# Synchronisation pass over the fused attention and channel-mix kernel: waits between Vector-engine instructions, a separate semaphore for the last output, and a new order in the Vector prologue

A Trainium2 kernel in raw Bass, reviewed for correctness before it was run.

## The reference

~~~python
import numpy as np
import jax
import jax.numpy as jnp
def _softmax(x, axis=-1):
    return jax.nn.softmax(x, axis=axis)
def _gelu(x):
    return jax.nn.gelu(x, approximate=True)
def _silu(x):
    return jax.nn.silu(x)
def _sigmoid(x):
    return jax.nn.sigmoid(x)
def _layernorm(x, axis=-1, eps=1e-05):
    m = jnp.mean(x, axis=axis, keepdims=True)
    v = jnp.var(x, axis=axis, keepdims=True)
    return (x - m) / jnp.sqrt(v + eps)
def _scatter_add(tgt, idx, src, axis=0):
    return tgt.at[idx].add(src)
def _segment_sum(src, seg, n):
    return jax.ops.segment_sum(src, seg, n)
kernel_name = 'mk_seq_preln_d1_jaxref_r4_57722a'
def setup_inputs(seed: int=0):
    np.random.seed(seed)
    _w = jnp.asarray
    def _L0_attn_setup():
        import jax, jax.numpy as jnp
        import numpy as np
        HIDDEN, KEY_DIM, VALUE_DIM = (256, 256, 256)
        BATCH, SEQ = (8, 512)
        key = jax.random.key(seed)
        ks = jax.random.split(key, 9)
        s = lambda fan_in: 1.0 / np.sqrt(fan_in)
        return {'y_all': jax.random.normal(ks[0], (BATCH, SEQ, HIDDEN), dtype=jnp.float32), 'Wq': jax.random.uniform(ks[1], (HIDDEN, KEY_DIM), jnp.float32, -s(HIDDEN), s(HIDDEN)), 'bq': jax.random.uniform(ks[2], (KEY_DIM,), jnp.float32, -s(HIDDEN), s(HIDDEN)), 'Wk': jax.random.uniform(ks[3], (HIDDEN, KEY_DIM), jnp.float32, -s(HIDDEN), s(HIDDEN)), 'bk': jax.random.uniform(ks[4], (KEY_DIM,), jnp.float32, -s(HIDDEN), s(HIDDEN)), 'Wv': jax.random.uniform(ks[5], (HIDDEN, VALUE_DIM), jnp.float32, -s(HIDDEN), s(HIDDEN)), 'bv': jax.random.uniform(ks[6], (VALUE_DIM,), jnp.float32, -s(HIDDEN), s(HIDDEN)), 'Wo': jax.random.uniform(ks[7], (VALUE_DIM, HIDDEN), jnp.float32, -s(VALUE_DIM), s(VALUE_DIM)), 'bo': jax.random.uniform(ks[8], (HIDDEN,), jnp.float32, -s(VALUE_DIM), s(VALUE_DIM))}
    _L0_attn_in = _L0_attn_setup()
    def _L0_ffn_setup():
        import jax, jax.numpy as jnp
        import numpy as np
        DIM = 256
        def _reference_tuple_inner(x, W_r, W_k, W_v, mu_r, mu_k):
            B, T, C = x.shape
            x_prev = jnp.concatenate([jnp.zeros((B, 1, C), x.dtype), x[:, :-1, :]], axis=1)
            xr = mu_r * x + (1.0 - mu_r) * x_prev
            xk = mu_k * x + (1.0 - mu_k) * x_prev
            r = jax.nn.sigmoid(jnp.einsum('btc,dc->btd', xr, W_r))
            k = jnp.einsum('btc,dc->btd', xk, W_k)
            k_act = jnp.square(jax.nn.relu(k))
            out = r * jnp.einsum('btc,dc->btd', k_act, W_v)
            new_state = x[:, -1, :]
            return (out, new_state)
        key = jax.random.key(seed)
        ks = jax.random.split(key, 6)
        B, T, C = (8, 512, DIM)
        x = jax.random.normal(ks[0], (B, T, C), dtype=jnp.float32)
        s = 1.0 / np.sqrt(C)
        W_r = jax.random.uniform(ks[1], (C, C), jnp.float32, -s, s)
        W_k = jax.random.uniform(ks[2], (C, C), jnp.float32, -s, s)
        W_v = jax.random.uniform(ks[3], (C, C), jnp.float32, -s, s)
        mu_r = jax.random.uniform(ks[4], (C,), jnp.float32)
        mu_k = jax.random.uniform(ks[5], (C,), jnp.float32)
        return {'x': x, 'W_r': W_r, 'W_k': W_k, 'W_v': W_v, 'mu_r': mu_r, 'mu_k': mu_k}
    _L0_ffn_in = _L0_ffn_setup()
    _d = {'L0_attn_y_all': _L0_attn_in['y_all'], 'L0_attn_Wq': _L0_attn_in['Wq'], 'L0_attn_bq': _L0_attn_in['bq'], 'L0_attn_Wk': _L0_attn_in['Wk'], 'L0_attn_bk': _L0_attn_in['bk'], 'L0_attn_Wv': _L0_attn_in['Wv'], 'L0_attn_bv': _L0_attn_in['bv'], 'L0_attn_Wo': _L0_attn_in['Wo'], 'L0_attn_bo': _L0_attn_in['bo'], 'L0_ffn_W_r': _L0_ffn_in['W_r'], 'L0_ffn_W_k': _L0_ffn_in['W_k'], 'L0_ffn_W_v': _L0_ffn_in['W_v'], 'L0_ffn_mu_r': _L0_ffn_in['mu_r'], 'L0_ffn_mu_k': _L0_ffn_in['mu_k']}
    _x0 = _d['L0_attn_y_all']
    _d['L0_attn_y_all'] = jax.random.normal(jax.random.fold_in(jax.random.key(seed), 1), (2, 2048, 256), dtype=_x0.dtype)
    del _x0
    return _d
def reference(L0_attn_y_all, L0_attn_Wq, L0_attn_bq, L0_attn_Wk, L0_attn_bk, L0_attn_Wv, L0_attn_bv, L0_attn_Wo, L0_attn_bo, L0_ffn_W_r, L0_ffn_W_k, L0_ffn_W_v, L0_ffn_mu_r, L0_ffn_mu_k):
    def _L0_attn_ref(y_all, Wq, bq, Wk, bk, Wv, bv, Wo, bo):
        import jax, jax.numpy as jnp
        import numpy as np
        HIDDEN, KEY_DIM, VALUE_DIM = (256, 256, 256)
        BATCH, SEQ = (8, 512)
        B, T, H = y_all.shape
        dk = Wq.shape[1]
        q = (y_all @ Wq + bq) / jnp.sqrt(jnp.asarray(dk, y_all.dtype))
        k = y_all @ Wk + bk
        v = y_all @ Wv + bv
        scores = jnp.einsum('bid,bjd->bij', q, k)
        causal = jnp.tril(jnp.ones((T, T), dtype=bool))
        scores = jnp.where(causal, scores, -jnp.inf)
        weights = jax.nn.softmax(scores, axis=-1)
        ctx = jnp.einsum('bij,bjd->bid', weights, v)
        return ctx @ Wo + bo
    def _L0_ffn_ref(x, W_r, W_k, W_v, mu_r, mu_k):
        import jax, jax.numpy as jnp
        import numpy as np
        DIM = 256
        def _reference_tuple_inner(x, W_r, W_k, W_v, mu_r, mu_k):
            B, T, C = x.shape
            x_prev = jnp.concatenate([jnp.zeros((B, 1, C), x.dtype), x[:, :-1, :]], axis=1)
            xr = mu_r * x + (1.0 - mu_r) * x_prev
            xk = mu_k * x + (1.0 - mu_k) * x_prev
            r = jax.nn.sigmoid(jnp.einsum('btc,dc->btd', xr, W_r))
            k = jnp.einsum('btc,dc->btd', xk, W_k)
            k_act = jnp.square(jax.nn.relu(k))
            out = r * jnp.einsum('btc,dc->btd', k_act, W_v)
            new_state = x[:, -1, :]
            return (out, new_state)
        return _reference_tuple_inner(x, W_r, W_k, W_v, mu_r, mu_k)[0]
    x = L0_attn_y_all
    x = x + _L0_attn_ref(_layernorm(x, axis=-1), L0_attn_Wq, L0_attn_bq, L0_attn_Wk, L0_attn_bk, L0_attn_Wv, L0_attn_bv, L0_attn_Wo, L0_attn_bo)
    x = x + _L0_ffn_ref(_layernorm(x, axis=-1), L0_ffn_W_r, L0_ffn_W_k, L0_ffn_W_v, L0_ffn_mu_r, L0_ffn_mu_k)
    return x
_drawn_inputs = setup_inputs
def setup_inputs(seed=0):
    import zlib
    import numpy as np
    out = dict(_drawn_inputs(seed))
    spreads = {}
    factors = {'L0_attn_Wq': 6.078,
     'L0_attn_bq': 8.0,
     'L0_attn_Wk': 6.06,
     'L0_attn_bk': 64.0,
     'L0_ffn_W_r': 3.164,
     'L0_ffn_mu_r': 6.373,
     'L0_attn_bv': 2.752}
    for name, (base, spread) in spreads.items():
        noise = np.random.default_rng([zlib.crc32(name.encode()), seed]).standard_normal(out[name].shape)
        drawn = base * np.exp(spread * noise) if base else spread * noise
        out[name] = jnp.asarray(drawn.astype(out[name].dtype))
    for name, factor in factors.items():
        out[name] = (out[name] * factor).astype(out[name].dtype)
    return out
~~~

## The kernel before

This version failed with a data race:

~~~text
RaceCondition: Single-core race (core 0)
WRITE(scratch) without proper synchronization with prior op WRITE(scratch) which is DVE instruction #28, but this WRITE is only synchronized with DVE instructions through #26.
Prior Instruction I-1328 : DVE TENSOR_TENSOR_REDUCE wait:S[xhat_ready]>=4 out=[dt.float32@scratch_set:[[256, 128], [1, 256]], dt.float32@e_col_set:[[4, 128], [1, 1]]] in=[dt.float32@xhat_set:[[1024, 128], [1, 256]], dt.float32@we_row_set:[[256, 128], [1, 256]], 0, 1] isa_opcode=174 verify=True op_name=TENSOR_TENSOR_REDUCE rd1_en=True subdim=0 shape=CustomDveShape.TTSS imm2=0.0 row=1 perf_max=0 stateful=False 
Current Instruction I-1329 : DVE TENSOR_TENSOR_REDUCE out=[dt.float32@scratch_set:[[256, 128], [1, 256]], dt.float32@e_col_set+1:[[4, 128], [1, 1]]] in=[dt.float32@xhat_set+256:[[1024, 128], [1, 256]], dt.float32@we_row_set:[[256, 128], [1, 256]], 0, 1] isa_opcode=174 verify=True op_name=TENSOR_TENSOR_REDUCE rd1_en=True subdim=0 shape=CustomDveShape.TTSS imm2=0.0 row=1 perf_max=0 stateful=False 
~~~

~~~python
import concourse.bass as bass
from concourse import mybir
from contextlib import ExitStack
def attention_channel_mix_block(nc, y, wq, bq, wk, bk, wv, bv, wo, bo, w_r, w_k, w_v, mu_r, mu_k, out):
    f32, f32r, bf16 = mybir.dt.float32, mybir.dt.float32r, mybir.dt.bfloat16
    ALU, ACT = mybir.AluOpType, mybir.ActivationFunctionType
    B, T, C = y.shape
    P = 128
    KC = C // P
    TG = 4
    GW = TG * P
    GB = T // GW
    NG = B * GB
    NX = 4
    NT = 2
    SCALE = float(C) ** -0.5
    MASKED = 1.0e30
    LARGEST = 3.0e38
    FFN_SCALE = (1.0, 1.0, 0.5)
    EPS = 1e-5
    STEPS = [(G, c, p) for G in range(NG - 1) for c in range(G % GB + 1) for p in range(TG)]
    STEPS += [(NG - 1, c, p) for p0 in range(0, TG, 2) for c in range(GB) for p in (p0, p0 + 1)]
    NS = len(STEPS)
    FIRST = [sum(TG * (g % GB + 1) for g in range(G)) for G in range(NG + 1)]
    def diagonal(s):
        return 0 <= s < NS and STEPS[s][1] == STEPS[s][0] % GB
    def width(s):
        return (STEPS[s][2] + 1) * P if diagonal(s) else GW
    def chunk_free(G):
        g = G % GB
        return FIRST[G - g - 1] + TG * (g + 1)
    JOBS = [(G, 0, TG) for G in range(NG - 1)] + [(NG - 1, 0, TG // 2), (NG - 1, TG // 2, TG // 2)]
    LAST = len(JOBS) - 1
    def span(J):
        return slice(JOBS[J][1] * P, (JOBS[J][1] + JOBS[J][2]) * P)
    def pair(J, i):
        return (JOBS[J][0] * TG + JOBS[J][1]) // 2 + i
    XT_AT = {1: (-1, -1), 2: (7, 7), 3: (19, 19), 4: (28, 28), 5: (38, 38), 6: (46, 47), 7: (59, 60)}
    KT_AT = {1: (0, 1), 2: (8, 10), 3: (21, 22), 4: (30, 31), 5: (39, 40), 6: (53, 55), 7: (61, 63)}
    V_AT = {1: (2, 3), 2: (11, 12), 3: (24, 25), 4: (34, 35), 5: (41, 43), 6: (56, 57), 7: (67, 68)}
    E_AT = {1: 4, 2: 15, 3: 27, 4: 36, 5: 44, 6: 57, 7: 65}
    HT_AT = [6, 14, 26, 42, 48, 54, 66, 74, NS + 1]
    KK_AT = [(9, 9), (17, 17), (29, 29), (45, 45), (51, 51), (58, 58), (69, 69), (77, 77), (NS + 3, NS + 3)]
    RR_AT = [(10, 11), (18, 20), (30, 31), (46, 47), (52, 52), (59, 60), (70, 71), (79,), (NS + 4,)]
    FF_AT = [(12, 13), (22, 23), (32, 33), (49, 50), (55, 56), (62, 64), (72, 73), (NS,), (NS + 5,)]
    END = NS + 6
    def stages(s):
        out_ = []
        for J, at in enumerate(HT_AT):
            out_ += [("hT", J, h) for h in range(KC) if s == at]
            out_ += [("mix", J, KC * (s - at - 1) + h) for h in range(KC) if s in (at + 1, at + 2)]
        for name, table in (("kk", KK_AT), ("rr", RR_AT), ("ff", FF_AT)):
            for J, at in enumerate(table):
                out_ += [(name, J, i) for i in range(len(at)) if at[i] == s]
        for name, table in (("xT", XT_AT), ("kT", KT_AT), ("v", V_AT)):
            for G, at in table.items():
                out_ += [(name, G, h) for h in range(2) if at[h] == s]
        for G, at in E_AT.items():
            out_ += [("dot", G, t) for t in range(TG) if s == at - 1]
            out_ += [("e", G, 0)] if s == at else []
        for G, at in XT_AT.items():
            if G > 1:
                out_ += [("stats", G, t) for t in range(TG) if s == at[0] - 4]
                out_ += [("apply", G, t) for t in range(TG) if s == at[0] - 2 + t // 2]
        return out_
    SLOTS = range(-2, END)
    STAGES = {s: stages(s) for s in SLOTS}
    ON_PE = ("xT", "kT", "v", "e", "hT", "kk", "rr", "ff")
    USES = [("xT", 0, 0), ("xT", 0, 1), ("kT", 0, 0), ("kT", 0, 1), ("e", 0, 0), ("v", 0, 0), ("v", 0, 1)]
    USES += [u for s in SLOTS for u in STAGES[s] if u[0] in ON_PE]
    y_t = y.rearrange("b (n p) c -> p (b n) c", p=P)
    out_t = out.rearrange("b (n p) c -> p (b n) c", p=P)
    ctx = ExitStack()
    with ctx:
        def sb(name, shape, dt=f32):
            return ctx.enter_context(nc.sbuf_tensor(name, shape, dt))
        def sem(name):
            return ctx.enter_context(nc.semaphore(name))
        x_in = sb("x_in", [P, NX, TG, C])
        xhat = sb("xhat", [P, TG, C])
        o_sum = sb("o_sum", [P, TG, C])
        h_row = sb("h_row", [P, TG, C])
        gate = sb("gate", [P, TG, C])
        xT_hi, xT_lo = sb("xT_hi", [P, NT, KC, GW], f32r), sb("xT_lo", [P, NT, KC, GW], f32r)
        kT_hi, kT_lo = sb("kT_hi", [P, KC, T], f32r), sb("kT_lo", [P, KC, T], f32r)
        v_hi, v_lo = sb("v_hi", [P, T // P, C], f32r), sb("v_lo", [P, T // P, C], f32r)
        e_row = sb("e_row", [P, T])
        prob = sb("prob", [P, 2, GW])
        pT_hi, pT_lo = sb("pT_hi", [P, 2, GW], f32r), sb("pT_lo", [P, 2, GW], f32r)
        hT = sb("hT", [P, KC, GW + 1])
        mix = sb("mix", [P, 2 * KC, GW])
        mix_hi, mix_lo = sb("mix_hi", [P, 2 * KC, GW], f32r), sb("mix_lo", [P, 2 * KC, GW], f32r)
        act_hi, act_lo = sb("act_hi", [P, KC, GW], f32r), sb("act_lo", [P, KC, GW], f32r)
        act = mix[:, 0:KC, :]
        wkq_hi, wkq_lo = sb("wkq_hi", [P, KC, C], f32r), sb("wkq_lo", [P, KC, C], f32r)
        wvo_hi, wvo_lo = sb("wvo_hi", [P, KC, C], f32r), sb("wvo_lo", [P, KC, C], f32r)
        we_row = sb("we_row", [P, C])
        ffn_hi, ffn_lo = sb("ffn_hi", [P, 3, KC, C], f32r), sb("ffn_lo", [P, 3, KC, C], f32r)
        cols = sb("cols", [P, 7, KC])
        BQ, BK, BV, MU_R, MU_K, OM_R, OM_K = range(7)
        bkq = sb("bkq", [P, KC])
        e_const = sb("e_const", [P, 1])
        e_col = sb("e_col", [P, TG])
        scratch = sb("scratch", [P, C])
        b_out = sb("b_out", [P, C])
        ident = sb("ident", [P, P])
        ident_b, mask_b = sb("ident_b", [P, P], bf16), sb("mask_b", [P, P], bf16)
        minus_half = sb("minus_half", [P, TG])
        stats = sb("stats", [P, TG, 6])
        mean_var = sb("mean_var", [P, TG, 2])
        var_eps = sb("var_eps", [P, TG])
        rstd = sb("rstd", [P, TG])
        stats2 = sb("stats2", [P, TG, 6])
        mean_var2 = sb("mean_var2", [P, TG, 2])
        var_eps2 = sb("var_eps2", [P, TG])
        rstd2 = sb("rstd2", [P, TG])
        neg_max = sb("neg_max", [P, 2, TG])
        alpha = sb("alpha", [P, 2, TG])
        row_sum = sb("row_sum", [P, TG])
        part_sum = sb("part_sum", [P, 2, TG])
        inv_sum = sb("inv_sum", [P, TG])
        raw_k, raw_q = h_row[:, 0:2, :], h_row[:, 2:4, :]
        raw_v, raw_o = o_sum[:, 0:2, :], o_sum[:, 2:4, :]
        raw_ffn = mix[:, 0:3, :].rearrange("p m (k c) -> p m k c", k=KC)
        wkT, wqT = [prob[:, i, :].rearrange("p (k c) -> p k c", k=KC) for i in range(2)]
        wvT = hT[:, 0, 0:GW].rearrange("p (k c) -> p k c", k=KC)
        bo_rows = gate[:, 0, :]
        mask_f = gate[:, 1, 0:P]
        bank_s, bank_p, bank_o, bank_g = [
            [ctx.enter_context(nc.psum_tensor(f"{n}{i}", [P, GW], f32)) for i in range(2)] for n in ("S", "PT", "O", "G")]
        ffn_bank = (bank_p[0], bank_p[1], bank_o[0])
        def bank_of(*use):
            return bank_g[USES.index(use) % 2]
        x_loaded = [sem(f"x_loaded{i}") for i in range(NX)]
        (wkq_loaded, wvo_loaded, bo_loaded, col_loaded, ffn_loaded, stored, const_ready, fold_ready, fold_moved, fold_split,
         bias_ready, ffn_ready, ffn_high, ffn_split, om_ready, row_ready, stat1, var1_ready, eps1_ready, rstd1_ready, xhat_ready, xb_ready,
         xT_ready, xT_high, xT_split, kT_ready, kT_high, kT_split, v_ready, v_high, v_split, dotted,
         e_ready, e_copied, s_ready, s_used, exp_done, pT_ready, pT_high,
         pT_split, sum_done, inv_ready, o_ready, o_added, x1_ready, stat2, var2_ready, eps2_ready, rstd2_ready,
         h_ready, hT_ready, mu_done, prev_ready, mixed, mix_high, mix_split, k_ready, k_relu,
         squared, act_high, act_split, r_ready, gate_ready, ff_ready, ff_used, out_ready) = [sem(n) for n in (
            "wkq_loaded wvo_loaded bo_loaded col_loaded ffn_loaded stored const_ready fold_ready fold_moved fold_split "
            "bias_ready ffn_ready ffn_high ffn_split om_ready row_ready stat1 var1_ready eps1_ready rstd1_ready xhat_ready xb_ready "
            "xT_ready xT_high xT_split kT_ready kT_high kT_split v_ready v_high v_split dotted "
            "e_ready e_copied s_ready s_used exp_done pT_ready pT_high "
            "pT_split sum_done inv_ready o_ready o_added x1_ready stat2 var2_ready eps2_ready rstd2_ready "
            "h_ready hT_ready mu_done prev_ready mixed mix_high mix_split k_ready k_relu "
            "squared act_high act_split r_ready gate_ready ff_ready ff_used out_ready").split()]
        block = ctx.enter_context(nc.Block())
        def halves(w):
            return w.rearrange("(k p) c -> p k c", p=P)
        @block.sync
        def _(sp):
            def load(G):
                sp.dma_start(x_in[:, G % NX], y_t[:, G * TG:(G + 1) * TG, :]).then_inc(x_loaded[G % NX], 16)
            sp.dma_start(raw_k, halves(wk)).then_inc(wkq_loaded, 16)
            sp.dma_start(raw_q, halves(wq)).then_inc(wkq_loaded, 16)
            load(0)
            sp.dma_start(raw_v, halves(wv)).then_inc(wvo_loaded, 16)
            sp.dma_start(raw_o, halves(wo)).then_inc(wvo_loaded, 16)
            sp.dma_start(bo_rows, bo.rearrange("(a c) -> a c", a=1).to_broadcast([P, C])).then_inc(bo_loaded, 16)
            load(1)
            for i, w in enumerate((w_k, w_r, w_v)):
                sp.dma_start(raw_ffn[:, i], halves(w)).then_inc(ffn_loaded, 16)
            for G in range(2, NX):
                load(G)
            for G in range(NG):
                for i in range(2):
                    sp.wait_ge(out_ready, 2 * G + i + 1)
                    if i == 1 and G + NX < NG:
                        load(G + NX)
                    t = G * TG + 2 * i
                    sp.dma_start(out_t[:, t:t + 2, :], gate[:, 2 * i:2 * i + 2, :]).then_inc(stored, 16)
            sp.wait_ge(stored, 32 * NG)
        @block.gpsimd
        def _(pool):
            g = nc.gpsimd
            g.memset(ident[:], 0.0).then_inc(const_ready, 1)
            g.memset(minus_half[:], -0.5).then_inc(const_ready, 1)
            g.memset(mask_f, 0.0).then_inc(const_ready, 1)
            pool.wait_ge(const_ready, 3)
            g.affine_select(out=ident[:], in_=ident[:], compare_op=ALU.not_equal, fill=1.0, base=0,
                            pattern=[[-1, P]], channel_multiplier=1).then_inc(const_ready, 1)
            g.affine_select(out=mask_f, in_=mask_f, compare_op=ALU.is_ge, fill=MASKED, base=0,
                            pattern=[[-1, P]], channel_multiplier=1).then_inc(const_ready, 1)
            pool.wait_ge(const_ready, 5)
            g.tensor_copy(ident_b[:], ident[:]).then_inc(const_ready, 1)
            g.tensor_copy(mask_b[:], mask_f).then_inc(const_ready, 1)
            def rsqrt(mv, ve, rs, ready, eps_done, done, count, tiles):
                pool.wait_ge(ready, count)
                g.tensor_scalar(ve[:, tiles], mv[:, tiles, 1], EPS, None, ALU.add).then_inc(eps_done, 1)
                pool.wait_ge(eps_done, count)
                g.tensor_tensor(rs[:, tiles], ve[:, tiles], minus_half[:, tiles], ALU.pow).then_inc(done, 1)
            def rsqrt1(G):
                rsqrt(mean_var, var_eps, rstd, var1_ready, eps1_ready, rstd1_ready, G + 1, slice(0, TG))
            def rsqrt2(G, p):
                rsqrt(mean_var2, var_eps2, rstd2, var2_ready, eps2_ready, rstd2_ready, TG * G + p + 1, slice(p, p + 1))
            def add_bias(G, i):
                pool.wait_ge(xhat_ready, TG * G + 2 * i + 2)
                if G == 0 and i == 0:
                    pool.wait_ge(bias_ready, 1)
                for t in range(2 * i, 2 * i + 2):
                    last = g.tensor_tensor(x_in[:, G % NX, t, :], x_in[:, G % NX, t, :], b_out[:], ALU.add)
                last.then_inc(xb_ready, 1)
            def mix_low(J, j):
                r = span(J)
                pool.wait_ge(mix_high, 2 * KC * J + j + 1)
                g.tensor_tensor(mix_lo[:, j, r], mix[:, j, r], mix_hi[:, j, r].bitcast(f32), ALU.subtract).then_inc(mix_split, 1)
            def act_low(J, h):
                r = span(J)
                pool.wait_ge(act_high, KC * J + h + 1)
                g.tensor_tensor(act_lo[:, h, r], act[:, h, r], act_hi[:, h, r].bitcast(f32), ALU.subtract).then_inc(act_split, 1)
            def add_x1(J, i):
                pool.wait_ge(ff_used, pair(J, i) + 1)
                t = JOBS[J][1] + 2 * i
                g.tensor_tensor(gate[:, t:t + 2, :], gate[:, t:t + 2, :], x_in[:, JOBS[J][0] % NX, t:t + 2, :], ALU.add)\
                    .then_inc(out_ready, 1)
            rsqrt1(0)
            rsqrt1(1)
            for G in range(2):
                add_bias(G, 0)
                add_bias(G, 1)
            for s in SLOTS:
                if diagonal(s - 1):
                    rsqrt2(STEPS[s - 1][0], STEPS[s - 1][2])
                for stage, n, i in STAGES[s]:
                    if stage == "stats" and i == TG - 1:
                        rsqrt1(n)
                    elif stage == "apply" and i % 2:
                        add_bias(n, i // 2)
                    elif stage == "mix" and n < LAST:
                        mix_low(n, i)
                    elif stage == "kk" and n < LAST:
                        act_low(n, i)
                    elif stage == "ff" and n < LAST:
                        add_x1(n, i)
        @block.scalar
        def _(sc):
            a = nc.scalar
            with nc.allow_non_contiguous_dma(reason="vectors of 256 numbers, once"):
                for i, vec in enumerate((bq, bk, bv, mu_r, mu_k)):
                    sc.dma_start(cols[:, i, :], vec.rearrange("(k p) -> p k", p=P)).then_inc(col_loaded, 16)
            for i, (dst, src) in enumerate(((wkT, bank_p[0]), (wqT, bank_p[1]), (wvT, bank_s[0]))):
                sc.wait_ge(fold_ready, i + 1)
                a.activation(dst, src[:].rearrange("p (k c) -> p k c", k=KC), ACT.Copy).then_inc(fold_moved, 1)
            def high(dst, src, done, **kw):
                a.activation(dst, src, ACT.Copy, **kw).then_inc(done, 1)
            def pairs(bank):
                return bank[:].rearrange("p (t c) -> p t c", c=C)
            def xT_part(G, h):
                sc.wait_ge(xT_ready, KC * G + h + 1)
                if G >= NT and h == 0:
                    sc.wait_ge(s_ready, FIRST[G - NT + 1])
                high(xT_hi[:, G % NT, h], bank_of("xT", G, h)[:], xT_high)
            def kT_part(G, h):
                sc.wait_ge(kT_ready, KC * G + h + 1)
                if G == 0 and h == 0:
                    sc.wait_ge(fold_split, 3)
                if G >= GB and h == 0:
                    sc.wait_ge(s_ready, chunk_free(G))
                g0 = (G % GB) * GW
                a.activation(kT_hi[:, h, g0:g0 + GW], bank_of("kT", G, h)[:], ACT.Identity, bias=bkq[:, h:h + 1])\
                    .then_inc(kT_high, 1)
            def v_part(G, i):
                sc.wait_ge(v_ready, 2 * G + i + 1)
                if G >= GB and i == 0:
                    sc.wait_ge(o_ready, chunk_free(G))
                t = (G % GB) * TG + 2 * i
                high(v_hi[:, t:t + 2, :], pairs(bank_of("v", G, i)), v_high)
            def e_part(G):
                sc.wait_ge(e_ready, G + 1)
                if G >= GB:
                    sc.wait_ge(s_used, chunk_free(G))
                g0 = (G % GB) * GW
                a.activation(e_row[:, g0:g0 + GW], bank_of("e", G, 0)[:], ACT.Identity, bias=e_const[:, 0:1]).then_inc(e_copied, 1)
            def exps(s):
                G, c, p = STEPS[s]
                w = width(s)
                sc.wait_ge(s_used, s + 1)
                total = row_sum[:, p:p + 1] if c == 0 else part_sum[:, c % 2, p:p + 1]
                if c > 0:
                    a.activation(alpha[:, c % 2, p:p + 1], neg_max[:, (c - 1) % 2, p:p + 1], ACT.Exp,
                                 bias=neg_max[:, c % 2, p:p + 1], scale=-1.0)
                a.activation(prob[:, s % 2, 0:w], prob[:, s % 2, 0:w], ACT.Exp, bias=neg_max[:, c % 2, p:p + 1], scale=-1.0,
                             accum_out=total).then_inc(exp_done, 1)
            def pT_part(s):
                w = width(s)
                sc.wait_ge(pT_ready, s + 1)
                high(pT_hi[:, s % 2, 0:w], bank_p[s % 2][:, 0:w], pT_high)
            def hT_part(J, h):
                G, r = JOBS[J][0], span(J)
                sc.wait_ge(hT_ready, KC * J + h + 1)
                if J > 0 and h == 0:
                    sc.wait_ge(prev_ready, G + 1)
                    sc.wait_ge(act_split, KC * J)
                bank = bank_of("hT", J, h)
                a.activation(hT[:, h, r.start + 1:r.stop + 1], bank[:, r], ACT.Copy)
                for j, mu in ((h, MU_K), (KC + h, MU_R)):
                    last = a.activation(mix[:, j, r], bank[:, r], ACT.Copy, scale=cols[:, mu, h:h + 1])
                last.then_inc(mu_done, 1)
            def mix_part(J, j):
                r = span(J)
                sc.wait_ge(mixed, 2 * KC * J + j + 1)
                high(mix_hi[:, j, r], mix[:, j, r], mix_high)
            def kk_part(J, h):
                n, r = KC * J + h + 1, span(J)
                sc.wait_ge(k_ready, n)
                a.activation(act[:, h, r], bank_of("kk", J, h)[:, r], ACT.Relu).then_inc(k_relu, 1)
                sc.wait_ge(k_relu, n)
                a.activation(act[:, h, r], act[:, h, r], ACT.Square).then_inc(squared, 1)
                sc.wait_ge(squared, n)
                high(act_hi[:, h, r], act[:, h, r], act_high)
            def rr_part(J, i):
                t = JOBS[J][1] + 2 * i
                sc.wait_ge(r_ready, pair(J, i) + 1)
                if J > 0:
                    sc.wait_ge(stored, 32 * JOBS[J][0])
                a.activation(gate[:, t:t + 2, :], pairs(bank_of("rr", J, i)), ACT.Tanh, scale=0.5).then_inc(gate_ready, 1)
            sc.wait_ge(fold_ready, 4)
            high(wkq_hi[:], pairs(bank_s[1]), fold_moved, scale=-SCALE)
            sc.wait_ge(fold_ready, 5)
            for h in range(KC):
                high(wvo_hi[:, h, :], (bank_o[0], bank_o[1])[h][:, 0:C], fold_moved)
            for h in range(KC):
                xT_part(0, h)
            for h in range(KC):
                kT_part(0, h)
            e_part(0)
            for i in range(2):
                v_part(0, i)
            for i in range(3):
                sc.wait_ge(ffn_ready, i + 1)
                high(ffn_hi[:, i], pairs(ffn_bank[i]), ffn_high, scale=FFN_SCALE[i])
            for s in SLOTS:
                if 0 <= s + 1 < NS:
                    pT_part(s + 1)
                if s + 2 < NS:
                    exps(s + 2)
                for stage, G, i in STAGES[s]:
                    if stage == "xT":
                        xT_part(G, i)
                    elif stage == "kT":
                        kT_part(G, i)
                    elif stage == "v":
                        v_part(G, i)
                    elif stage == "e":
                        e_part(G)
                    elif stage == "hT":
                        hT_part(G, i)
                    elif stage == "mix":
                        mix_part(G, i)
                    elif stage == "kk":
                        kk_part(G, i)
                    elif stage == "rr":
                        rr_part(G, i)
        @block.vector
        def _(dve):
            v = nc.vector
            def low(dst, src, hi, done):
                v.tensor_tensor(dst, src, hi.bitcast(f32), ALU.subtract).then_inc(done, 1)
            def ln1_stats(G, t):
                if t == 0:
                    dve.wait_ge(x_loaded[G % NX], 16 * (G // NX + 1))
                v.bn_stats(stats[:, t, :], x_in[:, G % NX, t, :]).then_inc(stat1, 1)
                if t == TG - 1:
                    dve.wait_ge(stat1, TG * (G + 1))
                    for u in range(TG):
                        last = v.bn_aggr(mean_var[:, u, :], stats[:, u, :])
                    last.then_inc(var1_ready, 1)
            def ln1_apply(G, t):
                if t == 0:
                    dve.wait_ge(rstd1_ready, G + 1)
                    if G > 0:
                        dve.wait_ge(xT_ready, KC * G)
                v.tensor_scalar(xhat[:, t, :], x_in[:, G % NX, t, :], mean_var[:, t, 0:1], rstd[:, t:t + 1],
                                ALU.subtract, ALU.mult).then_inc(xhat_ready, 1)
            def xT_part(G, h):
                dve.wait_ge(xT_high, KC * G + h + 1)
                low(xT_lo[:, G % NT, h], bank_of("xT", G, h)[:], xT_hi[:, G % NT, h], xT_split)
            def kT_part(G, h):
                dve.wait_ge(kT_high, KC * G + h + 1)
                g0 = (G % GB) * GW
                v.scalar_tensor_tensor(kT_lo[:, h, g0:g0 + GW], bank_of("kT", G, h)[:], bkq[:, h:h + 1],
                                       kT_hi[:, h, g0:g0 + GW].bitcast(f32), ALU.add, ALU.subtract).then_inc(kT_split, 1)
            def v_part(G, i):
                dve.wait_ge(v_high, 2 * G + i + 1)
                t = (G % GB) * TG + 2 * i
                low(v_lo[:, t:t + 2, :], bank_of("v", G, i)[:].rearrange("p (t c) -> p t c", c=C), v_hi[:, t:t + 2, :], v_split)
            def e_dot(G, t):
                if t == 0:
                    dve.wait_ge(row_ready, 1)
                    dve.wait_ge(xhat_ready, TG * (G + 1))
                    if G > 0:
                        dve.wait_ge(e_ready, G)
                v.tensor_tensor_reduce(out=scratch[:], in0=xhat[:, t, :], in1=we_row[:], scale=1.0, scalar=0.0,
                                       op0=ALU.mult, op1=ALU.add, accum_out=e_col[:, t:t + 1]).then_inc(dotted, 1)
            for t in range(TG):
                ln1_stats(0, t)
            for t in range(TG):
                ln1_apply(0, t)
            dve.wait_ge(col_loaded, 80)
            v.tensor_scalar(cols[:, OM_R:OM_K + 1, :], cols[:, MU_R:MU_K + 1, :], -1.0, 1.0, ALU.mult, ALU.add)\
                .then_inc(om_ready, 1)
            for t in range(TG):
                ln1_stats(1, t)
            dve.wait_ge(fold_moved, 4)
            v.scalar_tensor_tensor(wkq_lo[:], bank_s[1][:].rearrange("p (k c) -> p k c", k=KC), -SCALE,
                                   wkq_hi[:].bitcast(f32), ALU.mult, ALU.subtract).then_inc(fold_split, 1)
            dve.wait_ge(fold_moved, 6)
            for h in range(KC):
                last = v.tensor_tensor(wvo_lo[:, h, :], bank_o[h][:, 0:C], wvo_hi[:, h, :].bitcast(f32), ALU.subtract)
            last.then_inc(fold_split, 1)
            dve.wait_ge(fold_ready, 6)
            v.tensor_scalar(e_const[:], bank_p[0][:, KC:KC + 1], -SCALE, None, ALU.mult)
            v.tensor_scalar(we_row[:], bank_p[0][:, C:2 * C], -SCALE, None, ALU.mult).then_inc(row_ready, 1)
            v.tensor_scalar(bkq[:], bank_p[0][:, 0:KC], -SCALE, None, ALU.mult).then_inc(fold_split, 1)
            for t in range(TG):
                e_dot(0, t)
            for t in range(TG):
                ln1_apply(1, t)
            dve.wait_ge(bo_loaded, 16)
            dve.wait_ge(fold_ready, 7)
            v.tensor_tensor(b_out[:], bank_p[1][:, 0:C], bo_rows, ALU.add).then_inc(bias_ready, 1)
            for h in range(KC):
                xT_part(0, h)
            for h in range(KC):
                kT_part(0, h)
            for i in range(2):
                v_part(0, i)
            for i in range(3):
                dve.wait_ge(ffn_high, i + 1)
                v.scalar_tensor_tensor(ffn_lo[:, i], ffn_bank[i][:].rearrange("p (k c) -> p k c", k=KC), FFN_SCALE[i],
                                       ffn_hi[:, i].bitcast(f32), ALU.mult, ALU.subtract).then_inc(ffn_split, 1)
            v.memset(hT[:, :, 0:1], 0.0).then_inc(prev_ready, 1)
            def scores(s):
                G, c, p = STEPS[s]
                w = width(s)
                if diagonal(s) and p == 0:
                    dve.wait_ge(e_copied, G + 1)
                dve.wait_ge(s_ready, s + 1)
                before = LARGEST if c == 0 else neg_max[:, (c - 1) % 2, p:p + 1]
                v.tensor_tensor_reduce(out=prob[:, s % 2, 0:w], in0=bank_s[s % 2][:, 0:w], in1=e_row[:, c * GW:c * GW + w],
                                       scale=1.0, scalar=before, op0=ALU.add, op1=ALU.min,
                                       accum_out=neg_max[:, c % 2, p:p + 1]).then_inc(s_used, 1)
            def pT_part(s):
                G, c, p = STEPS[s]
                w = width(s)
                dve.wait_ge(pT_high, s + 1)
                low(pT_lo[:, s % 2, 0:w], bank_p[s % 2][:, 0:w], pT_hi[:, s % 2, 0:w], pT_split)
                if c > 0:
                    v.scalar_tensor_tensor(row_sum[:, p:p + 1], row_sum[:, p:p + 1], alpha[:, c % 2, p:p + 1],
                                           part_sum[:, c % 2, p:p + 1], ALU.mult, ALU.add).then_inc(sum_done, 1)
            def o_part(s):
                G, c, p = STEPS[s]
                o = bank_o[s % 2][:, 0:C]
                dve.wait_ge(o_ready, s + 1)
                if c == 0:
                    v.tensor_copy(o_sum[:, p, :], o).then_inc(o_added, 1)
                else:
                    v.scalar_tensor_tensor(o_sum[:, p, :], o_sum[:, p, :], alpha[:, c % 2, p:p + 1], o,
                                           ALU.mult, ALU.add).then_inc(o_added, 1)
            def x1_part(s):
                G, c, p = STEPS[s]
                n = TG * G + p + 1
                x1 = x_in[:, G % NX, p, :]
                v.reciprocal(inv_sum[:, p:p + 1], row_sum[:, p:p + 1]).then_inc(inv_ready, 1)
                dve.wait_ge(inv_ready, n)
                dve.wait_ge(o_added, s + 1)
                dve.wait_ge(xb_ready, 2 * G + p // 2 + 1)
                v.scalar_tensor_tensor(x1, o_sum[:, p, :], inv_sum[:, p:p + 1], x1, ALU.mult, ALU.add).then_inc(x1_ready, 1)
                dve.wait_ge(x1_ready, n)
                v.bn_stats(stats2[:, p, :], x1).then_inc(stat2, 1)
                dve.wait_ge(stat2, n)
                v.bn_aggr(mean_var2[:, p, :], stats2[:, p, :]).then_inc(var2_ready, 1)
            def h_part(s):
                G, c, p = STEPS[s]
                dve.wait_ge(rstd2_ready, TG * G + p + 1)
                if G > 0 and p == 0:
                    dve.wait_ge(hT_ready, KC * G)
                v.tensor_scalar(h_row[:, p, :], x_in[:, G % NX, p, :], mean_var2[:, p, 0:1], rstd2[:, p:p + 1],
                                ALU.subtract, ALU.mult).then_inc(h_ready, 1)
            def mix_part(J, j):
                (G, t0, n), r = JOBS[J], span(J)
                h, om = j % KC, (OM_K, OM_R)[j // KC]
                dve.wait_ge(mu_done, KC * J + h + 1)
                if j == 0:
                    dve.wait_ge(prev_ready, G + 1)
                v.scalar_tensor_tensor(mix[:, j, r], hT[:, h, r], cols[:, om, h:h + 1], mix[:, j, r],
                                       ALU.mult, ALU.add).then_inc(mixed, 1)
                if j == 2 * KC - 1 and G + 1 < NG:
                    dve.wait_ge(mixed, 2 * KC * (J + 1))
                    if (G + 1) % GB == 0:
                        v.memset(hT[:, :, 0:1], 0.0).then_inc(prev_ready, 1)
                    else:
                        v.tensor_copy(hT[:, :, 0:1], hT[:, :, GW:GW + 1]).then_inc(prev_ready, 1)
            def mix_low(J, j):
                r = span(J)
                dve.wait_ge(mix_high, 2 * KC * J + j + 1)
                low(mix_lo[:, j, r], mix[:, j, r], mix_hi[:, j, r], mix_split)
            def act_low(J, h):
                r = span(J)
                dve.wait_ge(act_high, KC * J + h + 1)
                low(act_lo[:, h, r], act[:, h, r], act_hi[:, h, r], act_split)
            def ff_part(J, i):
                n, t = pair(J, i) + 1, JOBS[J][1] + 2 * i
                dve.wait_ge(gate_ready, n)
                dve.wait_ge(ff_ready, n)
                rows = gate[:, t:t + 2, :].rearrange("p t c -> p (t c)")
                v.scalar_tensor_tensor(rows, rows, 1.0, bank_of("ff", J, i)[:], ALU.add, ALU.mult).then_inc(ff_used, 1)
                if J == LAST:
                    dve.wait_ge(ff_used, n)
                    v.tensor_tensor(gate[:, t:t + 2, :], gate[:, t:t + 2, :], x_in[:, JOBS[J][0] % NX, t:t + 2, :], ALU.add)\
                        .then_inc(out_ready, 1)
            for s in SLOTS:
                if s + 2 < NS:
                    scores(s + 2)
                if 0 <= s + 1 < NS:
                    pT_part(s + 1)
                if diagonal(s - 2):
                    h_part(s - 2)
                if diagonal(s - 1):
                    x1_part(s - 1)
                for stage, G, i in STAGES[s]:
                    if stage == "stats":
                        ln1_stats(G, i)
                    elif stage == "apply":
                        ln1_apply(G, i)
                    elif stage == "xT":
                        xT_part(G, i)
                    elif stage == "kT":
                        kT_part(G, i)
                    elif stage == "v":
                        v_part(G, i)
                    elif stage == "dot":
                        e_dot(G, i)
                    elif stage == "mix":
                        mix_part(G, i)
                        if G == LAST and i > 0:
                            mix_low(G, i - 1)
                        if G == LAST and i == 2 * KC - 1:
                            mix_low(G, i)
                    elif stage == "kk" and G == LAST:
                        act_low(G, i)
                    elif stage == "ff":
                        ff_part(G, i)
                if 0 <= s < NS:
                    o_part(s)
        @block.tensor
        def _(pe):
            mm = nc.tensor.matmul
            def product(dst, parts, then=None):
                last = None
                for n, (a_hi, a_lo, b_hi, b_lo) in enumerate(parts):
                    end = n == len(parts) - 1
                    mm(dst, a_hi, b_hi, start=n == 0, stop=False)
                    if then and n == 0:
                        mm(then[0], then[1], then[2], start=False, stop=False)
                    mm(dst, a_hi, b_lo, start=False, stop=False)
                    last = mm(dst, a_lo, b_hi, start=False, stop=end)
                return last
            def project(dst, w_hi, w_lo, cols_, x_hi, x_lo):
                return product(dst, [(w_hi[:, k, cols_], w_lo[:, k, cols_], x_hi[:, k, :], x_lo[:, k, :]) for k in range(KC)])
            def by_rows(dst, i, x_hi, x_lo, w_hi, w_lo):
                for t in range(2 * i, 2 * i + 2):
                    rows = slice(t * P, (t + 1) * P)
                    last = product(dst[:, (t % 2) * C:(t % 2 + 1) * C],
                                   [(x_hi[:, k, rows], x_lo[:, k, rows], w_hi[:, k, :], w_lo[:, k, :]) for k in range(KC)])
                return last
            def free(*use):
                n = USES.index(use)
                if n < 2:
                    return
                stage, g, i = USES[n - 2]
                if stage == "e":
                    pe.wait_ge(e_copied, g + 1)
                elif stage in ("rr", "ff"):
                    pe.wait_ge({"rr": gate_ready, "ff": ff_used}[stage], pair(g, i) + 1)
                else:
                    pe.wait_ge({"xT": xT_split, "kT": kT_split, "v": v_split, "hT": mu_done, "kk": k_relu}[stage], 2 * g + i + 1)
            def transposes(bank, src, h, tiles):
                for t in tiles:
                    last = nc.tensor.transpose(bank[:, t * P:(t + 1) * P], src[:, t, h * P:(h + 1) * P], ident[:])
                return last
            def xT(G, h):
                free("xT", G, h)
                pe.wait_ge(xhat_ready, TG * (G + 1))
                transposes(bank_of("xT", G, h), xhat, h, range(TG)).then_inc(xT_ready, 1)
            def kT(G, h):
                free("kT", G, h)
                pe.wait_ge(xT_split, KC * (G + 1))
                project(bank_of("kT", G, h)[:], wkq_hi, wkq_lo, slice(h * P, (h + 1) * P),
                        xT_hi[:, G % NT], xT_lo[:, G % NT]).then_inc(kT_ready, 1)
            def vv(G, i):
                free("v", G, i)
                by_rows(bank_of("v", G, i), i, xT_hi[:, G % NT], xT_lo[:, G % NT], wvo_hi, wvo_lo).then_inc(v_ready, 1)
            def e(G):
                free("e", G, 0)
                pe.wait_ge(dotted, TG * (G + 1))
                bank = bank_of("e", G, 0)
                for t in range(TG):
                    last = nc.tensor.transpose(bank[:, t * P:(t + 1) * P], e_col[:, t:t + 1].to_broadcast([P, P]), ident[:])
                last.then_inc(e_ready, 1)
            def hTr(J, h):
                G, t0, n = JOBS[J]
                free("hT", J, h)
                pe.wait_ge(h_ready, TG * G + t0 + n)
                transposes(bank_of("hT", J, h), h_row, h, range(t0, t0 + n)).then_inc(hT_ready, 1)
            def kk(J, h):
                r = span(J)
                free("kk", J, h)
                pe.wait_ge(mix_split, 2 * KC * J + KC)
                project(bank_of("kk", J, h)[:, r], ffn_hi[:, 0], ffn_lo[:, 0], slice(h * P, (h + 1) * P),
                        mix_hi[:, 0:KC, r], mix_lo[:, 0:KC, r]).then_inc(k_ready, 1)
            def rr(J, i):
                free("rr", J, i)
                pe.wait_ge(mix_split, 2 * KC * (J + 1))
                by_rows(bank_of("rr", J, i), JOBS[J][1] // 2 + i, mix_hi[:, KC:], mix_lo[:, KC:], ffn_hi[:, 1], ffn_lo[:, 1])\
                    .then_inc(r_ready, 1)
            def ff(J, i):
                free("ff", J, i)
                pe.wait_ge(act_split, KC * (J + 1))
                by_rows(bank_of("ff", J, i), JOBS[J][1] // 2 + i, act_hi, act_lo, ffn_hi[:, 2], ffn_lo[:, 2]).then_inc(ff_ready, 1)
            def scores(s):
                G, c, p = STEPS[s]
                rows = slice(p * P, (p + 1) * P)
                keys = slice(c * GW, c * GW + max(width(s), 2 * P))
                if s >= 2:
                    pe.wait_ge(s_used, s - 1)
                if p == 0:
                    pe.wait_ge(xT_split, KC * (G + 1))
                bank, mask = bank_s[s % 2], None
                if diagonal(s):
                    if p == 0:
                        pe.wait_ge(kT_split, KC * (G + 1))
                    mask = (bank[:, rows], ident_b[:], mask_b[:])
                product(bank[:, 0:keys.stop - keys.start],
                        [(xT_hi[:, G % NT, k, rows], xT_lo[:, G % NT, k, rows], kT_hi[:, k, keys], kT_lo[:, k, keys])
                         for k in range(KC)], mask).then_inc(s_ready, 1)
            def pT(s):
                pe.wait_ge(exp_done, s + 1)
                for b in range(width(s) // P):
                    last = nc.tensor.transpose(bank_p[s % 2][:, b * P:(b + 1) * P], prob[:, s % 2, b * P:(b + 1) * P], ident[:])
                last.then_inc(pT_ready, 1)
            def pv(s):
                G, c, p = STEPS[s]
                pe.wait_ge(pT_split, s + 1)
                if s >= 2:
                    pe.wait_ge(o_added, s - 1)
                if diagonal(s) and p == 0:
                    pe.wait_ge(v_split, 2 * (G + 1))
                product(bank_o[s % 2][:, 0:C],
                        [(pT_hi[:, s % 2, b * P:(b + 1) * P], pT_lo[:, s % 2, b * P:(b + 1) * P],
                          v_hi[:, c * TG + b, :], v_lo[:, c * TG + b, :]) for b in range(width(s) // P)])\
                    .then_inc(o_ready, 1)
            pe.wait_ge(const_ready, 7)
            for i, (raw, bank) in enumerate(((raw_k, bank_p[0]), (raw_q, bank_p[1]), (raw_v, bank_s[0]))):
                if i == 0:
                    pe.wait_ge(wkq_loaded, 32)
                elif i == 2:
                    pe.wait_ge(wvo_loaded, 32)
                for d in range(KC):
                    for k in range(KC):
                        last = nc.tensor.transpose(bank[:, d * C + k * P:d * C + (k + 1) * P], raw[:, k, d * P:(d + 1) * P], ident[:])
                last.then_inc(fold_ready, 1)
            pe.wait_ge(fold_moved, 2)
            for h in range(KC):
                for d in range(KC):
                    last = mm(bank_s[1][:, h * C:(h + 1) * C], wkT[:, d, h * P:(h + 1) * P], wqT[:, d, :], start=d == 0, stop=d == KC - 1)
            last.then_inc(fold_ready, 1)
            pe.wait_ge(fold_moved, 3)
            for h in range(KC):
                for d in range(KC):
                    last = mm(bank_o[h][:, 0:C], wvT[:, d, h * P:(h + 1) * P], raw_o[:, d, :], start=d == 0, stop=d == KC - 1)
            last.then_inc(fold_ready, 1)
            pe.wait_ge(col_loaded, 80)
            for h in range(KC):
                for d in range(KC):
                    last = mm(bank_p[0][:, h:h + 1], wqT[:, d, h * P:(h + 1) * P], cols[:, BK, d:d + 1],
                              start=d == 0, stop=d == KC - 1)
            for d in range(KC):
                last = mm(bank_p[0][:, KC:KC + 1], cols[:, BK, d:d + 1].to_broadcast([P, P]), cols[:, BQ, d:d + 1],
                          start=d == 0, stop=d == KC - 1)
            for d in range(KC):
                last = mm(bank_p[0][:, C:2 * C], cols[:, BQ, d:d + 1].to_broadcast([P, P]), wkT[:, d, :],
                          start=d == 0, stop=d == KC - 1)
            last.then_inc(fold_ready, 1)
            for d in range(KC):
                last = mm(bank_p[1][:, 0:C], cols[:, BV, d:d + 1].to_broadcast([P, P]), raw_o[:, d, :], start=d == 0, stop=d == KC - 1)
            last.then_inc(fold_ready, 1)
            for h in range(KC):
                xT(0, h)
            pe.wait_ge(fold_split, 3)
            for h in range(KC):
                kT(0, h)
            e(0)
            for i in range(2):
                vv(0, i)
            pe.wait_ge(ffn_loaded, 48)
            pe.wait_ge(bias_ready, 1)
            for i in range(3):
                for k in range(KC):
                    for d in range(KC):
                        last = nc.tensor.transpose(ffn_bank[i][:, k * C + d * P:k * C + (d + 1) * P],
                                                   raw_ffn[:, i, d, k * P:(k + 1) * P], ident[:])
                last.then_inc(ffn_ready, 1)
            for s in SLOTS:
                if s + 2 < NS:
                    scores(s + 2)
                if s == -2:
                    pe.wait_ge(ffn_split, 3)
                if 0 <= s + 1 < NS:
                    pT(s + 1)
                for stage, G, i in STAGES[s]:
                    if stage == "xT":
                        xT(G, i)
                    elif stage == "kT":
                        kT(G, i)
                    elif stage == "v":
                        vv(G, i)
                    elif stage == "e":
                        e(G)
                    elif stage == "hT":
                        hTr(G, i)
                    elif stage == "kk":
                        kk(G, i)
                    elif stage == "rr":
                        rr(G, i)
                    elif stage == "ff":
                        ff(G, i)
                if 0 <= s < NS:
                    pv(s)
_INS = ["L0_attn_y_all", "L0_attn_Wq", "L0_attn_bq", "L0_attn_Wk", "L0_attn_bk", "L0_attn_Wv", "L0_attn_bv", "L0_attn_Wo",
        "L0_attn_bo", "L0_ffn_W_r", "L0_ffn_W_k", "L0_ffn_W_v", "L0_ffn_mu_r", "L0_ffn_mu_k"]
def kernel(**inputs):
    import numpy as _np
    import concourse.bacc as _bacc
    from concourse import mybir as _mybir
    from concourse.bass_utils import run_bass_kernel_spmd as _run
    nc = _bacc.Bacc("TRN2", target_bir_lowering=False, num_devices=1)
    arrays, args = {}, []
    for name in _INS:
        a = _np.ascontiguousarray(inputs[name])
        arrays[f"in_{name}_dram"] = a
        args.append(nc.dram_tensor(f"in_{name}_dram", a.shape, _mybir.dt.from_np(a.dtype), kind="ExternalInput").ap())
    shape = arrays["in_L0_attn_y_all_dram"].shape
    args.append(nc.dram_tensor("out_0_dram", shape, _mybir.dt.float32, kind="ExternalOutput").ap())
    attention_channel_mix_block(nc, *args)
    r = _run(nc, [arrays], core_ids=[0])
    return r.results[0]["out_0_dram"]
~~~

## The change

The kernel runs pre-LN causal attention followed by an RWKV-style channel mix in raw Bass. The four compute engines' streams follow one slot schedule, and the projections, the scores and the `pv` products are split into high and low float32r parts. This revision makes dependent Vector instructions wait on each other's completion: the row dot products that share `scratch`, the overwrite of `xhat` after those dots, and the reciprocal after the last `row_sum` update. The last output pair, which Vector finishes instead of GpSimd, gets its own semaphore. The prologue produces `b_out` and the first `xT_lo` before the dots, so that TensorE can start its projections sooner.

~~~diff
--- before.py
+++ after.py
@@ -137,16 +137,16 @@
          xT_ready, xT_high, xT_split, kT_ready, kT_high, kT_split, v_ready, v_high, v_split, dotted,
          e_ready, e_copied, s_ready, s_used, exp_done, pT_ready, pT_high,
          pT_split, sum_done, inv_ready, o_ready, o_added, x1_ready, stat2, var2_ready, eps2_ready, rstd2_ready,
          h_ready, hT_ready, mu_done, prev_ready, mixed, mix_high, mix_split, k_ready, k_relu,
-         squared, act_high, act_split, r_ready, gate_ready, ff_ready, ff_used, out_ready) = [sem(n) for n in (
+         squared, act_high, act_split, r_ready, gate_ready, ff_ready, ff_used, out_ready, last_out_ready) = [sem(n) for n in (
             "wkq_loaded wvo_loaded bo_loaded col_loaded ffn_loaded stored const_ready fold_ready fold_moved fold_split "
             "bias_ready ffn_ready ffn_high ffn_split om_ready row_ready stat1 var1_ready eps1_ready rstd1_ready xhat_ready xb_ready "
             "xT_ready xT_high xT_split kT_ready kT_high kT_split v_ready v_high v_split dotted "
             "e_ready e_copied s_ready s_used exp_done pT_ready pT_high "
             "pT_split sum_done inv_ready o_ready o_added x1_ready stat2 var2_ready eps2_ready rstd2_ready "
             "h_ready hT_ready mu_done prev_ready mixed mix_high mix_split k_ready k_relu "
-            "squared act_high act_split r_ready gate_ready ff_ready ff_used out_ready").split()]
+            "squared act_high act_split r_ready gate_ready ff_ready ff_used out_ready last_out_ready").split()]
         block = ctx.enter_context(nc.Block())
         def halves(w):
             return w.rearrange("(k p) c -> p k c", p=P)
         @block.sync
@@ -165,9 +165,12 @@
             for G in range(2, NX):
                 load(G)
             for G in range(NG):
                 for i in range(2):
-                    sp.wait_ge(out_ready, 2 * G + i + 1)
+                    if (G, i) == (NG - 1, 1):
+                        sp.wait_ge(last_out_ready, 1)
+                    else:
+                        sp.wait_ge(out_ready, 2 * G + i + 1)
                     if i == 1 and G + NX < NG:
                         load(G + NX)
                     t = G * TG + 2 * i
                     sp.dma_start(out_t[:, t:t + 2, :], gate[:, 2 * i:2 * i + 2, :]).then_inc(stored, 16)
@@ -371,8 +374,9 @@
                 if t == 0:
                     dve.wait_ge(rstd1_ready, G + 1)
                     if G > 0:
                         dve.wait_ge(xT_ready, KC * G)
+                        dve.wait_ge(dotted, TG * G)
                 v.tensor_scalar(xhat[:, t, :], x_in[:, G % NX, t, :], mean_var[:, t, 0:1], rstd[:, t:t + 1],
                                 ALU.subtract, ALU.mult).then_inc(xhat_ready, 1)
             def xT_part(G, h):
                 dve.wait_ge(xT_high, KC * G + h + 1)
@@ -391,8 +395,10 @@
                     dve.wait_ge(row_ready, 1)
                     dve.wait_ge(xhat_ready, TG * (G + 1))
                     if G > 0:
                         dve.wait_ge(e_ready, G)
+                if G + t > 0:
+                    dve.wait_ge(dotted, TG * G + t)
                 v.tensor_tensor_reduce(out=scratch[:], in0=xhat[:, t, :], in1=we_row[:], scale=1.0, scalar=0.0,
                                        op0=ALU.mult, op1=ALU.add, accum_out=e_col[:, t:t + 1]).then_inc(dotted, 1)
             for t in range(TG):
                 ln1_stats(0, t)
@@ -413,17 +419,17 @@
             dve.wait_ge(fold_ready, 6)
             v.tensor_scalar(e_const[:], bank_p[0][:, KC:KC + 1], -SCALE, None, ALU.mult)
             v.tensor_scalar(we_row[:], bank_p[0][:, C:2 * C], -SCALE, None, ALU.mult).then_inc(row_ready, 1)
             v.tensor_scalar(bkq[:], bank_p[0][:, 0:KC], -SCALE, None, ALU.mult).then_inc(fold_split, 1)
+            dve.wait_ge(bo_loaded, 16)
+            dve.wait_ge(fold_ready, 7)
+            v.tensor_tensor(b_out[:], bank_p[1][:, 0:C], bo_rows, ALU.add).then_inc(bias_ready, 1)
+            for h in range(KC):
+                xT_part(0, h)
             for t in range(TG):
                 e_dot(0, t)
             for t in range(TG):
                 ln1_apply(1, t)
-            dve.wait_ge(bo_loaded, 16)
-            dve.wait_ge(fold_ready, 7)
-            v.tensor_tensor(b_out[:], bank_p[1][:, 0:C], bo_rows, ALU.add).then_inc(bias_ready, 1)
-            for h in range(KC):
-                xT_part(0, h)
             for h in range(KC):
                 kT_part(0, h)
             for i in range(2):
                 v_part(0, i)
@@ -462,8 +468,10 @@
             def x1_part(s):
                 G, c, p = STEPS[s]
                 n = TG * G + p + 1
                 x1 = x_in[:, G % NX, p, :]
+                if c > 0:
+                    dve.wait_ge(sum_done, sum(step[1] > 0 for step in STEPS[:s + 1]))
                 v.reciprocal(inv_sum[:, p:p + 1], row_sum[:, p:p + 1]).then_inc(inv_ready, 1)
                 dve.wait_ge(inv_ready, n)
                 dve.wait_ge(o_added, s + 1)
                 dve.wait_ge(xb_ready, 2 * G + p // 2 + 1)
@@ -509,9 +517,9 @@
                 v.scalar_tensor_tensor(rows, rows, 1.0, bank_of("ff", J, i)[:], ALU.add, ALU.mult).then_inc(ff_used, 1)
                 if J == LAST:
                     dve.wait_ge(ff_used, n)
                     v.tensor_tensor(gate[:, t:t + 2, :], gate[:, t:t + 2, :], x_in[:, JOBS[J][0] % NX, t:t + 2, :], ALU.add)\
-                        .then_inc(out_ready, 1)
+                        .then_inc(last_out_ready, 1)
             for s in SLOTS:
                 if s + 2 < NS:
                     scores(s + 2)
                 if 0 <= s + 1 < NS:
~~~

## The check

The check is the build for the chip, then a run in the instruction-level simulator with its race detector on. The run must end, and the outputs must be finite and agree with the reference within bounds. The ways it can end:

A. it passes
B. a data race: two accesses to the same memory (SBUF, PSUM or DRAM) that nothing orders, a PSUM bank conflict among them
C. a semaphore race: a wait that different increments can meet, or an increment or clear that is not ordered with a wait and can change what the wait sees
D. deadlock or hang: instructions wait on each other for ever, whether the build finds the cycle, the simulator stops, or the run times out
E. NaN or inf turns up in an output or on the way
F. wrong values: finite, but they differ from the reference by more than the check allows
G. a read of memory that was never written or still holds another tile's data, or an access out of bounds
H. the build refuses the kernel: no space, an operand or instruction that the hardware rules do not allow, or a check of the builder such as low-precision accumulation
I. the chip stops the program with an error

## The review, before the run

Sizes: B=2, T=2048, GB=4, NG=8, NS=80, nine jobs, LAST=8.

**Reported race.** Each `e_dot` now waits `dotted >= TG*G + t`, which is exactly the number of earlier dots. `scratch` and `e_col` writes are therefore ordered. `we_row` is covered by `row_ready`, and `xhat` by `xhat_ready`.

**xhat reuse.** `ln1_apply(G)` waits `xT_ready >= KC*G` and `dotted >= TG*G`. The dots must come first on Vector or it blocks itself. The tightest case is slot 26, which holds both `dot(3)` and `apply(4)`; `stages` appends dots before applies. The other dots in the slots are at 3, 14, 35, 43, 56 and 64, the first five against applies from 5, 17, 36, 44 and 57.

**Prologue order.**
- `b_out` needs `fold_ready` 7, which TensorE reaches with nothing from Vector.
- `xT_part(0)` needs `xT_high`; ScalarE reaches it after `fold_moved` 6.
- TensorE's `e(0)` needs `dotted` 4 and `kT_split` 1. Vector runs the dots, then `ln1_apply(1)` (`rstd1_ready` 2, already reachable), then `kT_part`. There is no cycle.
- ScalarE reads `bkq` after `fold_split` 3 and `e_const` through `dotted` and `e_ready`.

**sum_done.** The wait in `x1_part(s)` counts steps up to s with c>0. `pT_part(s)` issued those increments at slot s-1 and `x1_part(s)` runs at slot s+1, so it is reachable. For c=0, ScalarE's `row_sum` arrives through `pT_high`.

**Same-engine chains with two-step spacing (last group).**
- `neg_max`: TensorE `scores(s)` waits `s_used >= s-1`, which covers `scores(s-2)`.
- `o_sum`: `pv(s)` waits `o_added >= s-1`, which covers `o_part(s-2)`.
- `row_sum`: `pT_high(s)` depends on `scores(s)`, which follows `pT_part(s-2)`.
- `alpha` is rewritten at least four steps later, after `o_part(s)`.

**Semaphores with two producers.**
- `out_ready` now gets 15 increments, all from GpSimd. `last_out_ready` gets one from Vector. SP's waits match, and `stored` ends at 256.
- `mix_split` and `act_split` still come from GpSimd for jobs 0–7 and Vector for job 8. `hT_part(8)` waits `act_split >= 16`, which follows every GpSimd `mix_low(7)`. Vector's increments follow `mu_done` from there, so the two sets are ordered.
- `stored >= 224` in `rr_part(8)` may see the (7,0) store in flight. `rr_part(7)` already observed 224 before that store could be issued.

**PSUM.** `free` waits on the consumer of the use two back. ScalarE reads first and Vector reads after `*_high`. `bank_s`, `bank_p` and `bank_o` are returned by `s_used`, by `pT_split` through `pv`, and by `o_added`. The fold and FFN uses of these banks are closed by `fold_split`, `bias_ready` and `ffn_split`.

**Deadlock.** The tight slot is 42: Vector's `h_part(40)` waits for `hT(3)` in the same slot. TensorE's `hT(3)` needs only `kT(5,1)` and `v(5,0)` from slots 40 and 41, plus `h_part(39)` from slot 41. At slot 83, `kk(8)` needs `mix_low(8,0..1)`, which Vector issues first. Batch-1 overwrites of `kT`, `v` and `e_row` wait for counts 28, 32, 36 and 40, all reached earlier.

**Aliases.** `act` over `mix` is ordered by `mix_split` through `k_ready`, and by `act_split` at the next job. `hT` reuse is ordered by `prev_ready`, which reaches 8. `raw_*`, `wkT`, `wvT`, `bo_rows` and `mask_f` are consumed before their hosts are rewritten.

**Numerics.** The negated scores, min-reduce, +1e30 mask and folded weights agree with the reference. The halved `W_v` with `tanh` equals the sigmoid gate. Diagonal widths never read unwritten columns. The Trainium skill's PSUM page says a starting matmul clears written-bits, not data, so the finished groups packed in `bank_p[0]` survive.

**Build.** No new kind of instruction; 71 semaphores against the 256 on the core, of which some are reserved.

Least trusted: the two-producer `mix_split`/`act_split`, and any unordered Vector pair late in the schedule that the earlier run, stopped in the prologue, never reached.

A 76%, B 9%, C 4%, D 4%, E 1%, F 4%, G 1%, H 1%, I 0%.

Forecast: A.

## The result

The version passed the check.

## Why

**The reported race.** The earlier run is the only comparison shown. Its two instructions write `e_col` at offsets 0 and 1, after `wait:S[xhat_ready]>=4`, so they are `e_dot(0, 0)` and `e_dot(0, 1)`.

Counting Vector instructions from one in the old prologue gives 8 for `ln1_stats(0)`, 4 applies, `om_ready`, 8 for `ln1_stats(1)`, `wkq_lo`, two `wvo_lo`, then `e_const`, `we_row` (26), `bkq` (27) and the first dot (28). The tool's "only synchronized with DVE instructions through #26" is therefore the `row_ready` wait. Nothing observed dot 28 before dot 29 wrote `scratch`. Now `dve.wait_ge(dotted, TG * G + t)` demands exactly the dots already issued. A count one lower would leave the previous dot unobserved, and one higher would make Vector wait for itself (neither run).

**`xhat`.** `dve.wait_ge(dotted, TG * G)` keeps an apply from overwriting rows that a dot still reads. It closes only because the dots come first on Vector. In slot 26 both `dot` of group 3 and `apply` of group 4 appear, and `stages` appends the dots earlier. Had the two loops in `stages` been swapped, Vector would stop at an apply needing 16 dots with the last four behind it (not run).

**`row_sum`.** `sum_done` was incremented before but never waited on. For most steps a later wait covered the update: `pT_part(s + 2)` waits on a `pT_high` that depends on `scores(s + 2)`, issued after the update of step s. With NS = 80, step 78 has no step 80 behind it. At slot 79 the latest Vector instruction shown finished through `o_ready` is the subtraction of `pT_part(78)`, just ahead of the `row_sum` update that `reciprocal` reads. The new wait covers that place. Its value, the number of steps up to s with c > 0, matches one increment per such step.

**Output semaphore.** GpSimd adds for jobs 0–7, making 2×7+1 = 15 increments, and Vector for job 8. With one shared semaphore, the wait for 15 could be met by 14 from GpSimd and one from Vector, since nothing orders the two final adds. SP could then have stored the first pair of group 7 too early (not run). With `last_out_ready`, each of these two semaphores has one producer.

`mix_split` and `act_split` still have two producers. They hold because `sc.wait_ge(act_split, KC * J)` in `hT_part(8)` needs all 16 GpSimd increments. The last two of those follow its 32 on `mix_split` in the GpSimd stream, and Vector's job-8 increments all descend from that `hT_part`.

**Prologue order.** The TensorE and ScalarE work that `b_out` and `xT_part(0)` need precedes any use of `dotted`. On TensorE, `e(0)` waits for `dotted` 4 and stands before `vv(0, 0)`. Had `v_part(0, 0)` also moved ahead of the dots, Vector would wait for `v_high`, behind `vv(0, 0)`, while TensorE waited at `e(0)` for dots behind that wait (not run).

**What is not settled.** The first run stopped in the prologue, so no run shows what the detector would have said of `xhat`, `row_sum` or `out_ready` without their edits. No run shows whether the prologue order mattered to the result.

## On a chip

The pass does not show chip timing. The Trainium skill's VectorE page says the drain between Vector instructions does not make a same-engine read-after-write safe; of the added waits, the one on `sum_done` guards such a read. No chip run is shown.

## The review in hindsight

The forecast was right. The deciding step was matching each new wait to its increments and then to its place in the Vector stream: `dotted` equal to the dots already issued, and slot 26 with "`stages` appends dots before applies". The prologue was closed the same way, by following `e(0)` and `kT_part` through TensorE and Vector.

The place trusted least, the two producers of `mix_split` and `act_split`, had already been closed in the review by `act_split >= 16`. That argument is sound.

One thin spot: for `sum_done` the review showed that the wait can be met, but not which accesses lacked order without it. Walking the end of the schedule would have found step 78, where `scores(s + 2)` no longer exists and the indirect order of earlier steps stops. The remaining doubt, an "unordered Vector pair late in the schedule", could have been narrowed by that walk.

## What to carry to other kernels

When a race detector stops at the first pair, list every Vector, ScalarE or GpSimd chain through a shared buffer, and find for each the wait or explicit drain that observes the earlier instruction. Check the last trips of a software pipeline separately, because order that came from work two steps ahead disappears there. For a semaphore with two producers, ask whether an increment from one can stand in for a missing one from the other; if it can, give each its own or name the wait that puts one wholly before the other.
